# A change to a kernel

A Trainium2 kernel in raw Bass. Each change is traced through the code before it is run; then its result is given, and at the end why.

## The inputs

From the reference program:

~~~python
kernel_name = 'mk_cond_resid_d1_seqx_r4_586c96'
~~~

The reference program's inputs, by name, type and shape:

~~~text
x: float32 [128, 64, 1024]
cond_512: float32 [128, 128]
L0_cond_weights: float32 [4, 64, 64, 3]
L0_cond_biases: float32 [4, 64]
L0_cond_mod_w: float32 [4, 64, 128]
L0_cond_mod_b: float32 [4, 64]
~~~

## The kernel

This version passes the check below. Parts that the changes do not touch are left out, as marked.

~~~python
from contextlib import ExitStack
import concourse.bass as bass
from concourse import mybir
ALU = mybir.AluOpType
ACT = mybir.ActivationFunctionType
F32 = mybir.dt.float32
F32R = mybir.dt.float32r
B = 128
C = 64
NG = 4
NGR = B // NG
NC = NG * C
Q = 2
NQ = B // Q
L2 = 512
XW = L2 + 4
EC = 32
# ... lines 18 to 30 stand in the diff
    with ExitStack() as ctx:
        def sb(name, shape, dt=F32):
            return ctx.enter_context(nc.sbuf_tensor(name, shape, dt))
        def sem(name):
            return ctx.enter_context(nc.semaphore(name))
        X = sb("X", [128, XR, Q, XW])
# ... lines 37 to 55 stand in the diff
        B1l = sb("B1l", [128, 6, 2, C], F32R)
        B1dh = sb("B1dh", [128, 3, 2, C], F32R)
        B1dl = sb("B1dl", [128, 3, 2, C], F32R)
        Ch = sb("Ch", [128, 4, 128], F32R)
# ... lines 60 to 67 stand in the diff
        AA = sb("AA", [128, 4, B])
        DD = sb("DD", [128, 4, B])
        RR = sb("RR", [128, 4, B])
        tmp = sb("tmp", [128, 4, B])
        kt = sb("kt", [128, B])
        D10 = sb("D10", [128, B])
        D10c = sb("D10c", [128, B])
        D21 = sb("D21", [128, B])
        D32 = sb("D32", [128, B])
        inv3 = sb("inv3", [128, B])
# ... lines 78 to 104 stand in the diff
        pg = [psum(f"pg{i}") for i in range(NP)]
        pe_ = psum("pe")
        ps = psum("ps")
        s_in = {n: sem("i_" + n) for n in ("mwt", "st", "bb", "wt", "q3", "a2", "cw", "b1", "ed", "xe", "eye")}
        s_x = [sem(f"x{i}") for i in range(XR)]
        s_st = [sem(f"st{i}") for i in range(TR)]
        s_w = [sem("w0"), sem("w1")]
        s_xh, s_xl = sem("xh"), sem("xl")
        s_o, s_t, s_fin = sem("o"), sem("t"), sem("fin")
        s_c, s_ce = sem("c"), sem("ce")
        s_q3f, s_q3h, s_q3l = sem("q3f"), sem("q3h"), sem("q3l")
# ... lines 116 to 131 stand in the diff
            return eng.matmul(o, wl_, rh, start=False, stop=last)
        def lone_mm(eng, o, wh_, wl_, r, first, last):
            eng.matmul(o, wh_, r, start=first, stop=False)
            return eng.matmul(o, wl_, r, start=False, stop=last)
# ... lines 136 to 148 stand in the diff
        for c in range(1, B // EC):
            for k in range(4):
                edge_at[(EC // NG * c - 5 + k, 3)] = (c, k)
        lo, hi = slice(0, 64), slice(64, 128)
# ... lines 153 to 161 stand in the diff
            def load(n):
                if n >= XR:
                    sp.wait_ge(s_xl, n - XR + 1)
                sp.dma_start(X[:, n % XR], xin[n * Q:(n + 1) * Q].rearrange("b p k -> p b k")
                             ).then_inc(s_x[n % XR], 16)
            def store(n):
                sp.wait_ge(s_fin, n + 1)
# ... lines 169 to 201 stand in the diff
            for i in range(TR):
                sp.wait_ge(s_st[i], 16 * len(range(i, NQ, TR)))
        @block.tensor
        def _(pe):
            def conv(b):
                g, i = divmod(b, NG)
                n, q = divmod(b, Q)
# ... lines 209 to 246 stand in the diff
                    a_(o[0], 0, 0, True, True)
                    a_(o[1], 0, 1, True, False)
                    m = a_(o[1], 1, 0, False, True)
                elif u == 1:
                    m = a_(o[0], 1, 1, True, True)
                elif u == 2:
                    pe.wait_ge(s_q2h, 2 * g + 2)
                    pe.wait_ge(s_q2l, 2 * g + 2)
                    b_(o[0], 0, 0, True, False)
# ... lines 256 to 261 stand in the diff
                    b_(o[0], 2, 1, False, False)
                    b_(o[0], 2, 2, False, True)
                    m = b_(o[1], 3, 2, True, True)
                elif u == 4:
                    pe.wait_ge(s_gh, 2 * g + 1)
                    pe.wait_ge(s_gl, 3 * g + 1)
# ... lines 268 to 270 left out
                elif u == 5:
                    pe.wait_ge(s_gh, 2 * g + 2)
                    pe.wait_ge(s_gl, 3 * g + 3)
# ... lines 274 to 280 left out
            def edge(c, k):
                pe.wait_ge(s_ed, 5 * c + k + 1)
# ... lines 283 to 292 left out
                else:
                    for t in range(3):
                        m = pe.matmul(pe_[:, 0:4 * EC], E[:, 3, t, :], XB[:, :, t:t + 7:2], start=t == 0, stop=t == 2)
                m.then_inc(s_e, 1)
# ... lines 297 to 328 stand in the diff
                conv(b)
                if divmod(b, NG) in edge_at:
# ... lines 331 to 338 stand in the diff
            def x_high(n):
                act.wait_ge(s_x[n % XR], 16 * (n // XR + 1))
                if n >= XH:
                    act.wait_ge(s_o, Q * (n - XH + 1))
                act.copy(xh[:, n % XH], X[:, n % XR]).then_inc(s_xh, 1)
            def t_out(b):
# ... lines 345 to 348 left out
                act.activation(T[:, n % TR, b % Q], po[b % 2][:, :], ACT.Identity,
                               bias=cv[:, b:b + 1], scale=DD[:, 3, b:b + 1]).then_inc(s_t, 1)
            def q3_high(g):
                act.wait_ge(s_q3f, g + 1)
                if g:
                    act.wait_ge(s_c, cnt(g - 1, 1))
                act.copy(Q3h[:], Q3f[:]).then_inc(s_q3h, 1)
            def high(g, u):
                act.wait_ge(s_ce, cnt(g, u))
                if u < 2:
# ... lines 359 to 417 stand in the diff
                for x in units_of(b):
                    if x[1] != 5:
                        high(*x)
                if i == 3 and g + 3 < NGR:
                    q3_high(g + 3)
            t_out(B - 1)
# ... lines 424 to 497 stand in the diff
            low(1, 0)
# ... lines 499 to 506 stand in the diff
                    identity(g + 1)
                for x in units_of(b):
                    if x[1] < 4:
                        low(*x)
# ... lines 511 to 518 left out
        def _(dve):
            chain = [0]
            def link(ins):
                chain[0] += 1
                ins.then_inc(s_ch, 1)
                dve.wait_ge(s_ch, chain[0])
            def reached(ins):
                ins.then_inc(s_sc, 1)
            tt = dve.tensor_tensor
            bias = lambda l: BB[:, 0, l:l + 1]
            def x_low(n):
                dve.wait_ge(s_xh, n + 1)
                tt(xl[:, n % XH], X[:, n % XR], r32(xh[:, n % XH]), ALU.subtract).then_inc(s_xl, 1)
            def full(g, u):
# ... lines 533 to 570 stand in the diff
                if k == 0:
                    v = Y1[:, :, 0:7]
                    link(tt(v, pe_[:, 0:7 * EC].rearrange("p (b n) -> p b n", n=7), bc(b0z[:, cs], 7), ALU.add))
                    tt(ZE[lo, :, 1:8], v[lo], bc(D10[lo, cs], 7), ALU.mult)
                    tt(ZE[hi, :, 0:7], v[hi], bc(D10[hi, cs], 7), ALU.mult).then_inc(s_ed, 1)
                elif k == 1:
# ... lines 577 to 591 left out
                    m.then_inc(s_ed, 1)
                elif k == 2:
                    v = Y1[:, :, 0:10]
                    link(tt(v, pe_[:, 0:10 * EC].rearrange("p (b n) -> p b n", n=10), bc(DD[:, 2, cs], 10), ALU.mult))
                    for h, o in ((lo, 2), (hi, 0)):
                        m = dve.tensor_scalar(HH[h, :, o:o + 10], v[h], BB[h, 0, 2:3], None, ALU.add)
                    link(m)
# ... lines 599 to 605 stand in the diff
                    link(tt(v, pe_[:, 0:4 * EC].rearrange("p (b n) -> p b n", n=4), bc(DD[:, 3, cs], 4), ALU.mult))
                    for h, n, x in ((lo, 0, 1), (hi, 2, 4)):
                        for r, d in ((0, lo), (1, hi)):
# ... lines 609 to 611 left out
                    m.then_inc(s_ed, 1)
            def newton(l):
                link(tt(tmp[:, l], RR[:, l], RR[:, l], ALU.mult))
                link(tt(tmp[:, l], tmp[:, l], AA[:, l], ALU.mult))
# ... lines 616 to 704 stand in the diff
                if b % Q == 0 and b // Q + 2 < NQ:
# ... lines 706 to 715 stand in the diff
                    if k == 3 and c + 1 < B // EC:
                        edge_in(c + 1)
def layouts(x, cond_512, w, bia, mw, mb):
    import numpy as np
    f = np.float32
    B, C, L = x.shape
    xp = np.zeros((B, C, L + 8), f); xp[:, :, 4:L + 4] = x
    xin = np.ascontiguousarray(xp.reshape(B, C, L // 2 + 4, 2).transpose(0, 3, 1, 2)).reshape(B, 128, L // 2 + 4)
    xe = np.concatenate([xp[:, :, 3:12], xp[:, :, L - 4:L + 5]], axis=1).transpose(1, 0, 2)
    cw = np.zeros((2, C, 4, 2, C), f)
    for d in range(2):
        for r in range(2):
            for h in range(2):
                t = 2 * d + h - r
                if 0 <= t < 3: cw[r, :, d, h, :] = w[0, :, :, t]
                if 2 * d + h < 3: cw[r, :, 2 + d, h, :] = w[0, :, :, 2 * d + h]
    a2 = np.zeros((2, C, 8, C), f)
    for s in range(4):
        a2[:, :, 4 + s, :] = w[2, :, :, min(s, 2)]
# ... lines 735 to 744 stand in the diff
            q3[r, :, p, :] = w[3, :, :, min(2 * p + r, 2)].T
    ed = np.zeros((2, C, 4, 3, 2, C), f)
    for s in range(2):
# ... lines 748 to 759 stand in the diff
def kernel(x, cond_512, L0_cond_weights, L0_cond_biases, L0_cond_mod_w, L0_cond_mod_b):
    import numpy as np
    import concourse.bacc as bacc
# ... lines 763 to 773 left out
~~~

## The check

Each version is built for the chip and then run in the instruction-level simulator with its race detector on. The run must end, and the outputs must be finite and agree with the reference within bounds. A version can fail by a data race, a semaphore race, a deadlock, NaN or inf, wrong values, a read of memory that it has not written, or a refusal by the build. The simulator fills memory that was never written with NaN and refuses most reads of bytes that still belong to an earlier tile. The race detector takes semaphore waits and drains, with what follows from them, as order. Queue order serves between TensorE's matmuls and transposes, except in the row-tile case below; on another engine it does not order a compute instruction's write after an earlier compute instruction's read, whatever the distance. It also counts as data races, when nothing orders them, two engines on one PSUM bank and 32-partition quadrant, reads included; two matmuls from different row tiles of one tiling mode into one bank and quadrant; and two Pool instructions in which different Q7 cores both read or both write the same 16 partitions, the cores being counted from each operand's start partition. A wait on an engine's compute instruction covers its earlier compute instructions. Most reads of SBUF or PSUM bytes last written under another tensor's name are refused, padding included.

## Change 1, to the kernel above

~~~diff
--- before.py
+++ after.py
@@ -18,13 +18,15 @@
 XR = 4
 XH = 3
 TR = 3
-NP = 3
+NP = 4
+ND = 2
 EPS = 1e-8 * (C * 9)
-PROLOGUE = [(0, 0), (0, 1), (0, 2), (0, 3), (1, 0), (1, 1), (0, 4), (0, 5), (0, 6), (1, 2), (1, 3)]
-SLOTS = [[(1, 4), (2, 0), (2, 1)], [(1, 5), (1, 6)], [(2, 2)], [(2, 3)]]
+PROLOGUE = [(0, 0), (0, 1), (0, 2), (0, 3), (1, 0), (1, 1), (0, 4), (0, 5), (0, 6)]
+FIRST = [[(1, 2), (1, 3)], [(1, 4), (1, 5), (1, 6)], [(2, 0), (2, 1)], [(2, 2), (2, 3)]]
+SLOTS = [[(1, 4), (1, 5), (1, 6)], [(2, 0), (2, 1)], [(2, 2)], [(2, 3)]]
 def units_of(b):
     g, i = divmod(b, NG)
-    return [(g + d, u) for d, u in SLOTS[i] if g + d < NGR]
+    return [(g + d, u) for d, u in (SLOTS if g else FIRST)[i] if g + d < NGR]
 ORDER = PROLOGUE + [x for b in range(B) for x in units_of(b)]
 PLACE = {x: n for n, x in enumerate(ORDER)}
 def build(nc, xin, xe, cw, a2, b1, q3, ed, wt, mwt, bb, st, eye, out):
@@ -37,19 +39,18 @@
         xh = sb("xh", [128, XH, Q, XW], F32R)
         xl = sb("xl", [128, XH, Q, XW], F32R)
         T = sb("T", [128, TR, Q, L2])
-        Wf = sb("Wf", [128, 5, NC])
-        Wh = sb("Wh", [128, 2, 5 * NG, 2, C], F32R)
-        Wl = sb("Wl", [128, 2, 5 * NG, 2, C], F32R)
-        Gf = sb("Gf", [128, 4, NC])
-        Gh = sb("Gh", [128, 4, NC], F32R)
-        Gl = sb("Gl", [128, 3, NC], F32R)
-        Q2f = sb("Q2f", [128, 3, NC])
-        Q2h = sb("Q2h", [128, 3, NC], F32R)
-        Q2l = sb("Q2l", [128, 2, NC], F32R)
-        Q3f = sb("Q3f", [128, 2, NC])
-        Q3h = sb("Q3h", [128, 2, NC], F32R)
-        Q3l = sb("Q3l", [128, NC], F32R)
-        ID = sb("ID", [128, NC])
+        Wf = sb("Wf", [128, 2, 5, 128])
+        W = sb("W", [128, 2, 5, 2, 2, 2, 128], F32R)
+        Gf = sb("Gf", [128, 2, 4, 128])
+        Gh = sb("Gh", [128, 2, 4, 128], F32R)
+        Gl = sb("Gl", [128, 2, 3, 128], F32R)
+        Q2f = sb("Q2f", [128, 2, 3, 128])
+        Q2h = sb("Q2h", [128, 2, 3, 128], F32R)
+        Q2l = sb("Q2l", [128, 2, 2, 128], F32R)
+        Q3f = sb("Q3f", [128, 2, 2, 128])
+        Q3h = sb("Q3h", [128, 2, 2, 128], F32R)
+        Q3l = sb("Q3l", [128, 2, 128], F32R)
+        ID = sb("ID", [128, 2, 128])
         A2h = sb("A2h", [128, 512], F32R)
         A2l = sb("A2l", [128, 512], F32R)
         B1h = sb("B1h", [128, 6, 2, C], F32R)
@@ -60,8 +61,6 @@
         Cl = sb("Cl", [128, 4, 128], F32R)
         q3s = sb("q3s", [128, 2, C])
         E = sb("E", [128, 4, 3, 128])
-        MW = sb("MW", [128, 4, 128])
-        ST = sb("ST", [128, B])
         BB = sb("BB", [128, 2, 4])
         EYE = sb("EYE", [128, C])
         S = sb("S", [128, 4, B])
@@ -78,27 +77,28 @@
         b0z = sb("b0z", [128, B])
         cv = sb("cv", [128, B])
         one = sb("one", [128, 1])
+        A2f = sb("A2f", [128, 512])
+        Cf = sb("Cf", [128, 4, 128])
         XE = sb("XE", [128, B, 9])
         EP = sb("EP", [128, B, 4])
-        XS = sb("XS", [128, EC, 9])
         ZE = sb("ZE", [128, EC, 8])
         Y = sb("Y", [128, EC, 14])
         U = sb("U", [128, EC, 12])
         HH = sb("HH", [128, EC, 12])
-        XB = sb("XB", [128, EC, 9])
-        Y1 = sb("Y1", [128, EC, 13])
-        Y2 = sb("Y2", [128, EC, 12]); PAD = sb("PAD", [128, 4900])
-        WSM1 = sb("WSM1", [64, 2, C])
         b1s = sb("b1s", [128, 14, C])
-        A2f = sb("A2f", [128, 512])
-        Cf = sb("Cf", [128, 4, 128])
         Tw = T[0:64].rearrange("p s q k -> p (s q k)")
-        WT = Tw[:, 0:1536].rearrange("p (l t m) -> p l t m", l=4, t=3)
-        SQ = Tw[:, 1536:3072].rearrange("p (l t m) -> p l t m", l=4, t=3)
-        WSQ = X[0:64, XR - 1, 0, 0:512].rearrange("p (l m) -> p l m", l=4)
-        WSM = X[0:64, XR - 1, 1, 0:256].rearrange("p (l m) -> p l m", l=2)
-        b1p = Wf[:].rearrange("p v n -> p (v n)")
-        b1w = b1s[:].rearrange("p s i -> p (s i)")
+        WT = Tw[:, 0:768].rearrange("p (l t m) -> p l t m", l=4, t=3)
+        SQ = Tw[:, 768:2304].rearrange("p (l t m) -> p l t m", l=4, t=3)
+        flat = lambda t, a, e: t[:].rearrange("p a b -> p (a b)")[:, a:e]
+        flat3 = lambda t, a, e: t[:].rearrange("p a v b -> p (a v b)")[:, a:e]
+        MW = flat3(Gf, 0, 512).rearrange("p (l m) -> p l m", l=4)
+        ST = flat3(Gf, 512, 512 + B)
+        b1p = flat3(Wf, 0, 14 * C)
+        b1w = flat(b1s, 0, 14 * C)
+        XS = flat(b1s, 0, 9 * EC).rearrange("p (b n) -> p b n", n=9)
+        XB = flat(b1s, 9 * EC, 18 * EC).rearrange("p (b n) -> p b n", n=9)
+        Y1 = flat(AA, 0, 13 * EC).rearrange("p (b n) -> p b n", n=13)
+        Y2 = flat(RR, 0, 12 * EC).rearrange("p (b n) -> p b n", n=12)
         def psum(name):
             return ctx.enter_context(nc.psum_tensor(name, [128, 512], F32))
         po = [psum("po0"), psum("po1")]
@@ -116,16 +116,16 @@
         s_q2h, s_q2l, s_gh, s_gl, s_wh, s_wl = (sem(n) for n in ("q2h", "q2l", "gh", "gl", "wh", "wl"))
         s_id = sem("id")
         s_e, s_ed = sem("e"), sem("ed")
-        s_a2 = sem("a2l")
-        s_pp, s_ch, s_one, s_ms, s_sq, s_sc, s_k0, s_b1 = (
-            sem(n) for n in ("pp", "ch", "one", "ms", "sq", "sc", "k0", "b1"))
-        SC_SQ2, SC_A2, SC_SQ, SC_A, SC_D, SC_K1, SC_K2, SC_K3, SC_CV = range(1, 10)
-        K_A2, K_C, K_B1, K_B1D = 1, 2, 4, 8
+        s_a2, s_cl, s_b1d = sem("a2l"), sem("cl"), sem("b1d")
+        s_pp, s_ch, s_one, s_ms, s_sq, s_ss, s_sc, s_k0, s_b1, s_bs = (
+            sem(n) for n in ("pp", "ch", "one", "ms", "sq", "ss", "sc", "k0", "b1", "bs"))
+        SC_S, SC_SQ2, SC_A2, SC_D32, SC_A, SC_K1, SC_D, SC_K2, SC_K3, SC_CV = range(1, 11)
+        K_A2, K_C, K_B1, K_B1D = 1, 2, 3, 4
         r32 = lambda ap: ap.bitcast(F32)
         def bc(ap, n):
             return ap.unsqueeze(2).to_broadcast([ap.shape[0], ap.shape[1], n])
-        def bc2(ap, v, n):
-            return ap.unsqueeze(1).unsqueeze(3).to_broadcast([ap.shape[0], v, ap.shape[1], n])
+        def bc2(ap, n):
+            return ap.rearrange("p (a b) -> p a b", a=2).unsqueeze(2).to_broadcast([ap.shape[0], 2, n * C, 2])
         def split_mm(eng, o, wh_, wl_, rh, rl, first, last):
             eng.matmul(o, wh_, rh, start=first, stop=False)
             eng.matmul(o, wh_, rl, start=False, stop=False)
@@ -136,13 +136,12 @@
         def lone_low(eng, h, f):
             return eng.tensor_tensor(h, f, r32(h), ALU.subtract)
         gs = lambda ap, g: ap[:, g * NG:(g + 1) * NG]
-        v3 = lambda ap, v: ap.rearrange("p (v b o) -> p v b o", v=v, b=NG)
-        v4 = lambda ap: ap.rearrange("p v (b o) -> p v b o", b=NG)
-        def wv(t, g, v):
-            if t is Wf:
-                return t[:, v].rearrange("p v (b o) -> p (v b) o", b=NG)
-            return t[:, g % 2, v.start * NG:v.stop * NG, 0, :]
+        bank = lambda ap, v: ap[:, 0:256 * v].rearrange("p (a v m) -> p a v m", a=2, v=v)
+        cols = lambda ap: ap.rearrange("p a (m b) -> p a m b", b=2) if len(ap.shape) == 3 else ap.rearrange(
+            "p a v (m b) -> p a (v m) b", b=2)
         cnt = lambda g, u: PLACE[g, u] + 1
+        q3b = lambda: q3s[:].rearrange("p v o -> p (v o)").unsqueeze(2).to_broadcast([128, 2 * C, 2])
+        q3d = lambda g, a: D32[:, g * NG + 2 * a:g * NG + 2 * a + 2].unsqueeze(1).to_broadcast([128, 2 * C, 2])
         edge_at = {}
         for k in range(4):
             edge_at[(0, k)] = (0, k)
@@ -153,9 +152,9 @@
         block = ctx.enter_context(nc.Block())
         @block.sync
         def _(sp):
-            for n, dst, src in (("mwt", MW[:], mwt.rearrange("p (l m) -> p l m", l=4)),
+            for n, dst, src in (("mwt", MW, mwt.rearrange("p (l m) -> p l m", l=4)),
+                                ("b1", b1w[:, 2 * C:6 * C], b1),
                                 ("bb", BB[:], bb.rearrange("p (k l) -> p k l", k=2)),
-                                ("b1", b1w, b1),
                                 ("q3", q3s[:], q3.rearrange("p (k o) -> p k o", k=2)),
                                 ("eye", EYE[:], eye)):
                 sp.dma_start(dst, src).then_inc(s_in[n], 16)
@@ -169,33 +168,28 @@
                 sp.dma_start(out[n * Q:(n + 1) * Q].rearrange("b p k -> p b k"), T[:, n % TR]
                              ).then_inc(s_st[n % TR], 16)
             def cross(g, part):
+                w = r32(W[:, g % 2])
+                a, e = (0, 2) if part == 0 else (2, 5)
+                f = min(e, 4)
                 sp.wait_ge(s_wh, 2 * g + part + 1)
                 sp.wait_ge(s_wl, 2 * g + part + 1)
-                a, e = (0, 2) if part == 0 else (2, 5)
-                f = min(e, 4)
-                for t in (Wh, Wl):
-                    w = r32(t[:, g % 2])
-                    sp.dma_start(w[hi, a * NG:e * NG, 1, :], w[lo, a * NG:e * NG, 0, :]).then_inc(s_w[g % 2], 16)
-                    sp.dma_start(w[lo, (a + 1) * NG:(f + 1) * NG, 1, :], w[hi, a * NG:f * NG, 0, :]
-                                 ).then_inc(s_w[g % 2], 16)
-            for n in range(XR - 1):
+                sp.dma_start(w[hi, a:e, :, :, 1], w[lo, a:e, :, :, 0]).then_inc(s_w[g % 2], 16)
+                sp.dma_start(w[lo, a + 1:f + 1, :, :, 1], w[hi, a:f, :, :, 0]).then_inc(s_w[g % 2], 16)
+            for n in range(XR):
                 load(n)
             sp.dma_start(XE[:], xe).then_inc(s_in["xe"], 16)
             cross(0, 0)
             cross(0, 1)
-            sp.wait_ge(s_sc, SC_CV)
-            load(XR - 1)
             for g in range(NGR):
                 n = NG // Q * g
                 if n + XR < NQ:
                     load(n + XR)
-                if g + 1 < NGR:
-                    cross(g + 1, 0)
                 if n:
                     store(n - 1)
                 if n + 1 + XR < NQ:
                     load(n + 1 + XR)
                 if g + 1 < NGR:
+                    cross(g + 1, 0)
                     cross(g + 1, 1)
                 store(n)
             store(NQ - 1)
@@ -209,38 +203,38 @@
                 if i == 0:
                     pe.wait_ge(s_wh, 2 * g + 2)
                     pe.wait_ge(s_wl, 2 * g + 2)
-                    pe.wait_ge(s_w[g % 2], 8 * 16 * (g // 2 + 1))
+                    pe.wait_ge(s_w[g % 2], 2 * 16 * ND * (g // 2 + 1))
                 if q == 0:
                     pe.wait_ge(s_xh, n + 1)
                     pe.wait_ge(s_xl, n + 1)
                 if b >= 2:
                     pe.wait_ge(s_t, b - 1)
                 for j in range(5):
-                    w = [t[:, g % 2, j * NG + i].rearrange("p r o -> p (r o)") for t in (Wh, Wl)]
+                    w = [W[:, g % 2, j, t, i // 2].rearrange("p r (o b) -> p (r o) b", b=2)[:, :, i % 2] for t in range(2)]
                     m = split_mm(pe, po[b % 2][:, :], w[0], w[1], xh[:, n % XH, q, j:j + L2], xl[:, n % XH, q, j:j + L2],
                                  j == 0, j == 4)
                 m.then_inc(s_o, 1)
             def unit(g, u):
                 n = PLACE[g, u]
-                o = [pg[n % NP][:, 0:NC], pg[n % NP][:, NC:2 * NC]]
+                o = [bank(pg[n % NP], 1)[:, :, 0]] if u in (1, 6) else [bank(pg[n % NP], 2)[:, :, v] for v in range(2)]
                 if n >= NP:
                     pe.wait_ge(s_ce, n - NP + 1)
                 def a_(o, p, d, first, last):
                     w = [t[:, 256 * p + 128 * d:256 * p + 128 * d + 128] for t in (A2h, A2l)]
                     if p == 0:
-                        return split_mm(pe, o, *w, Q3h[:, 0, :], Q3l[:], first, last)
-                    return lone_mm(pe, o, *w, Q3h[:, 1, :], first, last)
+                        return split_mm(pe, o, *w, Q3h[:, :, 0], Q3l[:], first, last)
+                    return lone_mm(pe, o, *w, Q3h[:, :, 1], first, last)
                 def b_(o, v, p, first, last):
                     if p < 2:
                         w = [t[:, 2 * v - p + 1].rearrange("p r i -> p (r i)") for t in (B1h, B1l)]
-                        return split_mm(pe, o, *w, Q2h[:, p, :], Q2l[:, p, :], first, last)
+                        return split_mm(pe, o, *w, Q2h[:, :, p], Q2l[:, :, p], first, last)
                     w = [t[:, v - 1].rearrange("p r i -> p (r i)") for t in (B1dh, B1dl)]
-                    return lone_mm(pe, o, *w, Q2h[:, 2, :], first, last)
+                    return lone_mm(pe, o, *w, Q2h[:, :, 2], first, last)
                 def c_(o, v, p, first, last):
                     d = v - p
                     if p < 3:
-                        return split_mm(pe, o, Ch[:, d, :], Cl[:, d, :], Gh[:, p, :], Gl[:, p, :], first, last)
-                    return lone_mm(pe, o, Ch[:, 2 + d, :], Cl[:, 2 + d, :], Gh[:, 3, :], first, last)
+                        return split_mm(pe, o, Ch[:, d, :], Cl[:, d, :], Gh[:, :, p], Gl[:, :, p], first, last)
+                    return lone_mm(pe, o, Ch[:, 2 + d, :], Cl[:, 2 + d, :], Gh[:, :, 3], first, last)
                 if u == 0:
                     pe.wait_ge(s_q3h, g + 1)
                     pe.wait_ge(s_q3l, 2 * g + 2)
@@ -256,6 +250,8 @@
                     b_(o[0], 0, 1, False, True)
                     b_(o[1], 1, 0, True, False)
                     b_(o[1], 1, 1, False, False)
+                    if g == 0:
+                        pe.wait_ge(s_b1d, 1)
                     m = b_(o[1], 1, 2, False, True)
                 elif u == 3:
                     b_(o[0], 2, 0, True, False)
@@ -297,32 +293,40 @@
             for n in ("mwt", "st"):
                 pe.wait_ge(s_in[n], 16)
             for l in range(4):
-                m = pe.matmul(ps[:, l * 128:l * 128 + 128], MW[:, l, :], ST[:, :], start=True, stop=True)
+                m = pe.matmul(ps[:, l * 128:l * 128 + 128], MW[:, l, :], ST, start=True, stop=True)
             m.then_inc(s_pp, 1)
+            def energy(l):
+                o = pe_[:, 0:128] if l == 2 else ps[:, l * 128:l * 128 + 128]
+                for t in range(3):
+                    m = pe.matmul(o, SQ[:, l, t], tmp[0:64, l, :], start=t == 0, stop=t == 2)
+                return m
+            pe.wait_ge(s_sq, 1)
             pe.wait_ge(s_sc, SC_SQ2)
-            pe.matmul(ps[:, 256:384], WSQ[:, 2, :], tmp[0:64, 2, :], start=True, stop=True).then_inc(s_pp, 1)
-            pe.wait_ge(s_sc, SC_SQ)
+            energy(2).then_inc(s_pp, 1)
+            pe.wait_ge(s_sq, 2)
+            pe.wait_ge(s_ss, 1)
             for l in (0, 1, 3):
-                m = pe.matmul(ps[:, l * 128:l * 128 + 128], WSQ[:, l, :], tmp[0:64, l, :], start=True, stop=True)
+                m = energy(l)
             m.then_inc(s_pp, 1)
             pe.wait_ge(s_a2, 1)
             for x in PROLOGUE[:2]:
                 unit(*x)
-            pe.wait_ge(s_b1, 8)
+            pe.wait_ge(s_b1, 1)
             for x in PROLOGUE[2:6]:
                 unit(*x)
-            pe.wait_ge(s_sc, SC_D)
+            pe.wait_ge(s_in["ed"], 16)
+            pe.wait_ge(s_sc, SC_K1)
+            for t in range(3):
+                m = pe.matmul(pe_[0:64, 0:128], E[0:64, 1, t, 0:64], tmp[0:64, 0, :], start=t == 0, stop=t == 2)
+            m.then_inc(s_pp, 1)
+            pe.wait_ge(s_cl, 1)
             for x in PROLOGUE[6:9]:
                 unit(*x)
-            pe.wait_ge(s_sc, SC_K1)
-            pe.matmul(pe_[:, 0:128], WSM1[:].rearrange("p r i -> p (r i)"), tmp[0:64, 0, :], start=True, stop=True
-                      ).then_inc(s_pp, 1)
-            for x in PROLOGUE[9:]:
-                unit(*x)
-            pe.wait_ge(s_sc, SC_K2)
-            pe.matmul(pe_[:, 0:128], WSM[:, 0, :], tmp[0:64, 1, :], start=True, stop=True).then_inc(s_pp, 1)
-            pe.wait_ge(s_sc, SC_K3)
-            pe.matmul(pe_[:, 0:128], WSM[:, 1, :], tmp[0:64, 3, :], start=True, stop=True).then_inc(s_pp, 1)
+            for l, k, at in ((2, 1, SC_K2), (3, 3, SC_K3)):
+                pe.wait_ge(s_sc, at)
+                for t in range(3):
+                    m = pe.matmul(pe_[0:64, 0:128], WT[:, l, t], tmp[0:64, k, :], start=t == 0, stop=t == 2)
+                m.then_inc(s_pp, 1)
             for b in range(B):
                 for x in units_of(b):
                     unit(*x)
@@ -331,8 +335,7 @@
                     edge(*edge_at[divmod(b, NG)])
         @block.scalar
         def _(act):
-            for n, dst, src in (("st", ST[:], st),
-                                ("wt", WT, wt.rearrange("p (l t m) -> p l t m", l=4, t=3)),
+            for n, dst, src in (("st", ST, st), ("wt", WT, wt.rearrange("p (l t m) -> p l t m", l=4, t=3)),
                                 ("a2", A2f[:], a2), ("cw", Cf[:], cw.rearrange("p (d m) -> p d m", d=4)),
                                 ("ed", E[:], ed.rearrange("p (l t m) -> p l t m", l=4, t=3))):
                 act.dma_start(dst, src).then_inc(s_in[n], 16)
@@ -359,59 +362,66 @@
                     v = slice(0, 2) if u == 0 else slice(2, 3)
                     if g:
                         act.wait_ge(s_c, cnt(g - 1, 3))
-                    act.copy(Q2h[:, v], Q2f[:, v]).then_inc(s_q2h, 1)
+                    act.copy(Q2h[:, :, v], Q2f[:, :, v]).then_inc(s_q2h, 1)
                 elif u < 4:
                     v = slice(0, 2) if u == 2 else slice(2, 4)
                     if g:
                         act.wait_ge(s_c, cnt(g - 1, 6))
-                    act.copy(Gh[:, v], Gf[:, v]).then_inc(s_gh, 1)
+                    act.copy(Gh[:, :, v], Gf[:, :, v]).then_inc(s_gh, 1)
                 else:
                     v = slice(0, 2) if u == 4 else slice(2, 5)
                     if g >= 2:
                         act.wait_ge(s_o, NG * (g - 1))
-                    act.copy(wv(Wh, g, v), wv(Wf, g, v)).then_inc(s_wh, 1)
+                    act.copy(W[:, g % 2, v, 0, :, 0].rearrange("p v a m -> p a v m"), Wf[:, :, v]).then_inc(s_wh, 1)
             act.wait_ge(s_one, 1)
             act.activation(one[:], one[:], ACT.Sqrt)
             act.wait_ge(s_in["wt"], 16)
-            act.activation(SQ[:, 0:2], WT[:, 0:2], ACT.Square)
-            act.activation(SQ[:, 3], WT[:, 3], ACT.Square).then_inc(s_sq, 1)
+            twice = lambda l: WT[:, l].unsqueeze(2).to_broadcast([64, 3, 2, C])
+            pairs = lambda l: SQ[:, l].rearrange("p t (d m) -> p t d m", d=2)
+            act.activation(pairs(2), twice(2), ACT.Square).then_inc(s_sq, 1)
             act.wait_ge(s_in["a2"], 16)
             act.copy(A2h[:], A2f[:]).then_inc(s_k0, 1)
+            for l in (0, 1):
+                act.activation(pairs(l), twice(l), ACT.Square)
+            act.activation(pairs(3), twice(3), ACT.Square).then_inc(s_sq, 1)
+            act.wait_ge(s_sc, SC_S)
+            act.activation(tmp[:, 0:2], S[:, 0:2], ACT.Square)
+            act.activation(tmp[:, 3], S[:, 3], ACT.Square).then_inc(s_ss, 1)
+            act.wait_ge(s_sc, SC_A2)
+            act.activation(RR[:, 2, :], AA[:, 2, :], ACT.Sqrt).then_inc(s_ss, 1)
             act.wait_ge(s_in["cw"], 16)
             act.copy(Ch[:], Cf[:]).then_inc(s_k0, 1)
-            act.wait_ge(s_sc, SC_A2)
-            act.activation(RR[:, 2, :], AA[:, 2, :], ACT.Sqrt).then_inc(s_sq, 1)
             q3_high(0)
             act.wait_ge(s_sc, SC_A)
             act.activation(RR[:, 0:2, :], AA[:, 0:2, :], ACT.Sqrt)
-            act.activation(RR[:, 3, :], AA[:, 3, :], ACT.Sqrt).then_inc(s_sq, 1)
-            act.wait_ge(s_b1, 6)
-            for h in range(2):
-                act.copy(B1h[:, :, h, :], b1s[:, 2 * h:2 * h + 11:2, :]).then_inc(s_k0, 1)
-            for h in range(2):
-                for r in range(2):
-                    a, p = 2 + 2 * h + r, slice(64 * r, 64 * r + 64)
-                    act.copy(B1dh[p, 0:2, h, :], b1s[p, a:a + 5:4, :])
-                    act.copy(B1dh[p, 2, h, :], b1s[p, 10 + r, :]).then_inc(s_k0, 1)
+            act.activation(RR[:, 3, :], AA[:, 3, :], ACT.Sqrt).then_inc(s_ss, 1)
+            act.wait_ge(s_bs, 6)
+            act.copy(B1h[:, :, 0, :], b1s[:, 0:11:2, :])
+            act.copy(B1h[:, :, 1, :], b1s[:, 2:13:2, :]).then_inc(s_k0, 1)
             high(0, 0)
             high(0, 1)
+            for r in range(2):
+                p = slice(64 * r, 64 * r + 64)
+                for h in range(2):
+                    a = 2 + 2 * h + r
+                    act.copy(B1dh[p, 0:2, h, :], b1s[p, a:a + 5:4, :])
+                m = act.copy(B1dh[p, 2, :, :], b1s[p, 10 + r, :].unsqueeze(1).to_broadcast([64, 2, C]))
+            m.then_inc(s_k0, 1)
+            q3_high(1)
             x_high(0)
             high(0, 2)
-            q3_high(1)
             high(0, 3)
             high(1, 0)
             high(1, 1)
             high(0, 4)
             high(0, 6)
             x_high(1)
-            high(1, 2)
-            high(1, 3)
             q3_high(2)
             for b in range(B):
                 g, i = divmod(b, NG)
-                if b == 0:
+                if b == 1:
                     act.wait_ge(s_sc, SC_CV)
-                else:
+                if b:
                     t_out(b - 1)
                 if b % Q == 0 and b // Q + 2 < NQ:
                     x_high(b // Q + 2)
@@ -424,74 +434,64 @@
         @block.gpsimd
         def _(pool):
             pool.memset(one[:], 1.0).then_inc(s_one, 1)
+            pool.memset(b1w[:, 0:2 * C], 0.0)
+            pool.memset(b1w[:, 6 * C:14 * C], 0.0)
+            pool.memset(b1p, 0.0).then_inc(s_ms, 1)
             for d in range(2):
-                pool.memset(r32(Wh[0:64, d, 0:NG, 1, :]), 0.0)
-                pool.memset(r32(Wl[0:64, d, 0:NG, 1, :]), 0.0)
-            pool.memset(b1p[:, 0:14 * C], 0.0)
+                pool.memset(r32(W[lo, d, 0, :, :, 1]), 0.0)
             for t in (ZE, Y, U, HH):
-                last = pool.memset(t[:], 0.0)
-            last.then_inc(s_ms, 1)
-            pool.wait_ge(s_ms, 1)
-            pool.wait_ge(s_in["b1"], 16)
-            src, dst = b1w, b1p
-            for n in range(1, 7):
-                a, e = 2 * C, (6 + n) * C
-                pool.tensor_tensor(dst[:, a:e], src[:, a:e], src[:, a - C:e - C], ALU.add).then_inc(s_b1, 1)
-                pool.wait_ge(s_b1, n)
-                src, dst = dst, src
-            pool.wait_ge(s_k0, K_B1)
-            for h in range(2):
-                m = pool.tensor_tensor(B1l[:, :, h, :], b1s[:, 2 * h:2 * h + 11:2, :], r32(B1h[:, :, h, :]),
-                                       ALU.subtract)
-            m.then_inc(s_b1, 1)
+                m = pool.memset(t[:], 0.0)
+            m.then_inc(s_ms, 1)
+            pool.wait_ge(s_ms, 2)
             def q3_full(g):
                 if g:
                     pool.wait_ge(s_q3h, g)
                     pool.wait_ge(s_q3l, 2 * g)
-                pool.tensor_tensor(v4(Q3f[:]), q3s[:].unsqueeze(2).to_broadcast([128, 2, NG, C]),
-                                   bc2(gs(D32, g), 2, C), ALU.mult).then_inc(s_q3f, 1)
+                for a in range(2):
+                    m = pool.tensor_tensor(Q3f[:, a].rearrange("p v (o b) -> p (v o) b", b=2), q3b(), q3d(g, a), ALU.mult)
+                m.then_inc(s_q3f, 1)
             def q3_low(g):
                 pool.wait_ge(s_q3h, g + 1)
-                pool.tensor_tensor(Q3l[:], Q3f[:, 0, :], r32(Q3h[:, 0, :]), ALU.subtract).then_inc(s_q3l, 1)
+                pool.tensor_tensor(Q3l[:], Q3f[:, :, 0], r32(Q3h[:, :, 0]), ALU.subtract).then_inc(s_q3l, 1)
                 pool.wait_ge(s_q3l, 2 * g + 1)
-                lone_low(pool, Q3h[64:128, 1, :], Q3f[64:128, 1, :]).then_inc(s_q3l, 1)
+                lone_low(pool, Q3h[hi, :, 1], Q3f[hi, :, 1]).then_inc(s_q3l, 1)
                 pool.wait_ge(s_q3l, 2 * g + 2)
             def low(g, u):
                 if u == 0:
                     pool.wait_ge(s_q2h, 2 * g + 1)
-                    pool.tensor_tensor(Q2l[:], Q2f[:, 0:2], r32(Q2h[:, 0:2]), ALU.subtract).then_inc(s_q2l, 1)
+                    pool.tensor_tensor(Q2l[:], Q2f[:, :, 0:2], r32(Q2h[:, :, 0:2]), ALU.subtract).then_inc(s_q2l, 1)
                 elif u == 1:
                     pool.wait_ge(s_q2h, 2 * g + 2)
                     pool.wait_ge(s_q2l, 2 * g + 1)
-                    lone_low(pool, Q2h[64:128, 2, :], Q2f[64:128, 2, :]).then_inc(s_q2l, 1)
+                    lone_low(pool, Q2h[hi, :, 2], Q2f[hi, :, 2]).then_inc(s_q2l, 1)
                     pool.wait_ge(s_q2l, 2 * g + 2)
                 elif u == 2:
                     pool.wait_ge(s_gh, 2 * g + 1)
-                    pool.tensor_tensor(Gl[:, 0:2], Gf[:, 0:2], r32(Gh[:, 0:2]), ALU.subtract).then_inc(s_gl, 1)
+                    pool.tensor_tensor(Gl[:, :, 0:2], Gf[:, :, 0:2], r32(Gh[:, :, 0:2]), ALU.subtract).then_inc(s_gl, 1)
                 elif u == 3:
                     pool.wait_ge(s_gh, 2 * g + 2)
-                    pool.tensor_tensor(Gl[:, 2], Gf[:, 2], r32(Gh[:, 2]), ALU.subtract).then_inc(s_gl, 1)
+                    pool.tensor_tensor(Gl[:, :, 2], Gf[:, :, 2], r32(Gh[:, :, 2]), ALU.subtract).then_inc(s_gl, 1)
                     pool.wait_ge(s_gl, 3 * g + 2)
-                    lone_low(pool, Gh[64:128, 3, :], Gf[64:128, 3, :]).then_inc(s_gl, 1)
+                    lone_low(pool, Gh[hi, :, 3], Gf[hi, :, 3]).then_inc(s_gl, 1)
                     pool.wait_ge(s_gl, 3 * g + 3)
             def identity(g):
                 if g:
                     pool.wait_ge(s_ce, cnt(g - 1, 5))
-                pool.tensor_tensor(ID[:].rearrange("p (b o) -> p b o", b=NG), EYE[:].unsqueeze(1).to_broadcast([128, NG, C]),
-                                   bc(inv3[:, g * NG:(g + 1) * NG], C), ALU.mult).then_inc(s_id, 1)
+                pool.tensor_tensor(cols(ID[:]), EYE[:].unsqueeze(1).unsqueeze(3).to_broadcast([128, 2, C, 2]),
+                                   bc2(gs(inv3, g), 1), ALU.mult).then_inc(s_id, 1)
             def finish(n):
                 pool.wait_ge(s_t, Q * (n + 1))
                 pool.wait_ge(s_ed, 5 * (n * Q // EC) + 5)
                 e = T[:, n % TR, :, :]
                 pool.tensor_copy(e[:, :, 0:2], EP[:, n * Q:(n + 1) * Q, 0:2])
                 pool.tensor_copy(e[:, :, L2 - 2:L2], EP[:, n * Q:(n + 1) * Q, 2:4]).then_inc(s_fin, 1)
-            q3_low(0)
-            low(0, 0)
-            low(0, 1)
+            pool.wait_ge(s_k0, K_B1)
+            for h in range(2):
+                m = pool.tensor_tensor(B1l[:, :, h, :], b1s[:, 2 * h:2 * h + 11:2, :], r32(B1h[:, :, h, :]), ALU.subtract)
+            m.then_inc(s_b1, 1)
             q3_full(1)
             q3_low(1)
-            low(0, 2)
-            low(0, 3)
+            pool.tensor_tensor(Cl[:], Cf[:], r32(Ch[:]), ALU.subtract).then_inc(s_cl, 1)
             pool.wait_ge(s_sc, SC_D)
             pool.wait_ge(s_in["eye"], 16)
             identity(0)
@@ -499,8 +499,6 @@
             low(1, 1)
             q3_full(2)
             q3_low(2)
-            low(1, 2)
-            low(1, 3)
             for b in range(B):
                 g, i = divmod(b, NG)
                 if i == 0 and g + 1 < NGR:
@@ -533,38 +531,38 @@
                 n = PLACE[g, u]
                 dve.wait_ge(s_c, n + 1)
                 src = pg[n % NP]
-                two, lone = v3(src[:, :], 2), v3(src[:, 0:NC], 1)
                 if u < 2:
                     if g:
                         dve.wait_ge(s_q2h, 2 * g - 1 + u)
                         dve.wait_ge(s_q2l, 2 * g - 1 + u)
                     if u == 0:
-                        m = tt(v4(Q2f[:, 0:2]), two, bc2(gs(D21, g), 2, C), ALU.mult)
+                        m = tt(cols(Q2f[:, :, 0:2]), cols(bank(src, 2)), bc2(gs(D21, g), 2), ALU.mult)
                     else:
-                        m = tt(v4(Q2f[:, 2:3]), lone, bc2(gs(D21, g), 1, C), ALU.mult)
+                        m = tt(cols(Q2f[:, :, 2]), cols(bank(src, 1)), bc2(gs(D21, g), 1), ALU.mult)
                 elif u < 4:
                     if g:
                         dve.wait_ge(s_gh, 2 * g - 3 + u)
                         dve.wait_ge(s_gl, 3 * g - 2 if u == 2 else 3 * g)
-                    m = tt(v4(Gf[:, 2 * u - 4:2 * u - 2]), two, bc2(gs(D10c, g), 2, C), ALU.mult)
+                    m = tt(cols(Gf[:, :, 2 * u - 4:2 * u - 2]), cols(bank(src, 2)), bc2(gs(D10c, g), 2), ALU.mult)
                 elif u < 6:
                     if g:
                         dve.wait_ge(s_wh, 2 * g - 5 + u)
-                    m = tt(v4(Wf[:, 2 * u - 8:2 * u - 6]), two, bc2(gs(S[:, 0], g), 2, C), ALU.mult)
+                    m = tt(cols(Wf[:, :, 2 * u - 8:2 * u - 6]), cols(bank(src, 2)), bc2(gs(S[:, 0], g), 2), ALU.mult)
                     if u == 5:
                         link(m)
                         dve.wait_ge(s_id, g + 1)
-                        m = tt(Wf[0:64, 2], Wf[0:64, 2], ID[0:64], ALU.add)
+                        m = tt(Wf[lo, :, 2], Wf[lo, :, 2], ID[lo], ALU.add)
                 else:
-                    m = tt(v4(Wf[:, 4:5]), lone, bc2(gs(S[:, 0], g), 1, C), ALU.mult)
+                    m = tt(cols(Wf[:, :, 4]), cols(bank(src, 1)), bc2(gs(S[:, 0], g), 1), ALU.mult)
                 m.then_inc(s_ce, 1)
             def w_low(g, part):
                 v = slice(0, 2) if part == 0 else slice(2, 5)
                 dve.wait_ge(s_wh, 2 * g + part + 1)
-                tt(wv(Wl, g, v), wv(Wf, g, v), r32(wv(Wh, g, v)), ALU.subtract).then_inc(s_wl, 1)
+                w = [W[:, g % 2, v, t, :, 0].rearrange("p v a m -> p a v m") for t in range(2)]
+                tt(w[1], Wf[:, :, v], r32(w[0]), ALU.subtract).then_inc(s_wl, 1)
             def edge_in(c):
                 cs = slice(c * EC, (c + 1) * EC)
-                tt(XS[:], XE[:, cs, :], bc(S[:, 0, cs], 9), ALU.mult).then_inc(s_ed, 1)
+                tt(XS, XE[:, cs, :], bc(S[:, 0, cs], 9), ALU.mult).then_inc(s_ed, 1)
             def edge(c, k):
                 cs = slice(c * EC, (c + 1) * EC)
                 dve.wait_ge(s_e, 4 * c + k + 1)
@@ -599,7 +597,7 @@
                     link(tt(Y1[:, :, 0:11], HH[:, :, 1:12], HH[:, :, 0:11], ALU.add))
                     link(tt(Y2[:, :, 0:10], Y1[:, :, 1:11], Y1[:, :, 0:10], ALU.add))
                     link(tt(Y1[:, :, 0:9], Y2[:, :, 1:10], Y2[:, :, 0:9], ALU.add))
-                    dve.scalar_tensor_tensor(out=XB[:], in0=Y1[:, :, 0:9], scalar=0.125, in1=bc(S[:, 3, cs], 9),
+                    dve.scalar_tensor_tensor(out=XB, in0=Y1[:, :, 0:9], scalar=0.125, in1=bc(S[:, 3, cs], 9),
                                              op0=ALU.mult, op1=ALU.mult).then_inc(s_ed, 1)
                 else:
                     v = Y1[:, :, 0:4]
@@ -616,89 +614,102 @@
                 link(dve.tensor_scalar(tmp[:, l], tmp[:, l], -0.5, 1.5, ALU.mult, ALU.add))
                 link(tt(DD[:, l], tmp[:, l], RR[:, l], ALU.mult))
             psv = ps[:, :].rearrange("p (l b) -> p l b", l=4)
-            dve.wait_ge(s_in["wt"], 16)
-            link(tt(SQ[:, 2], WT[:, 2], WT[:, 2], ALU.mult))
-            link(tt(WSQ[:, 2, :], SQ[:, 2, 0], SQ[:, 2, 1], ALU.add))
-            tt(WSQ[:, 2, :], WSQ[:, 2, :], SQ[:, 2, 2], ALU.add)
+            bsum = [b1w, b1p, 0]
+            def static_sums(k):
+                for _ in range(k):
+                    src, dst, n = bsum
+                    a, e = 2 * C, (7 + n) * C
+                    tt(dst[:, a:e], src[:, a:e], src[:, a - C:e - C], ALU.add).then_inc(s_bs, 1)
+                    dve.wait_ge(s_bs, n + 1)
+                    bsum[:] = dst, src, n + 1
+            dve.wait_ge(s_in["b1"], 16)
+            dve.wait_ge(s_ms, 1)
+            static_sums(3)
             dve.wait_ge(s_in["bb"], 16)
             dve.wait_ge(s_pp, 1)
-            link(tt(S[:], psv, bc(BB[:, 1, :], B), ALU.add))
+            reached(tt(S[:], psv, bc(BB[:, 1, :], B), ALU.add))
+            dve.wait_ge(s_sc, SC_S)
             reached(tt(tmp[:, 2], S[:, 2], S[:, 2], ALU.mult))
-            tt(tmp[:, 0:2], S[:, 0:2], S[:, 0:2], ALU.mult)
-            tt(tmp[:, 3], S[:, 3], S[:, 3], ALU.mult)
+            tt(D21[:], S[:, 1], S[:, 2], ALU.mult)
+            static_sums(1)
             dve.wait_ge(s_pp, 2)
-            reached(dve.tensor_scalar(AA[:, 2], psv[:, 2], EPS, None, ALU.add))
-            dve.wait_ge(s_sq, 1)
-            tt(WSQ[:, 0:2], SQ[:, 0:2, 0], SQ[:, 0:2, 1], ALU.add)
-            link(tt(WSQ[:, 3], SQ[:, 3, 0], SQ[:, 3, 1], ALU.add))
-            tt(WSQ[:, 0:2], WSQ[:, 0:2], SQ[:, 0:2, 2], ALU.add)
-            reached(tt(WSQ[:, 3], WSQ[:, 3], SQ[:, 3, 2], ALU.add))
-            dve.wait_ge(s_sq, 2)
+            reached(dve.tensor_scalar(AA[:, 2], pe_[:, 0:128], EPS, None, ALU.add))
+            dve.wait_ge(s_k0, K_A2)
+            tt(A2l[:], A2f[:], r32(A2h[:]), ALU.subtract).then_inc(s_a2, 1)
+            dve.wait_ge(s_ss, 2)
             link(dve.reciprocal(RR[:, 2], RR[:, 2]))
             newton(slice(2, 3))
-            link(tt(D32[:], DD[:, 2], S[:, 3], ALU.mult))
+            reached(tt(D32[:], DD[:, 2], S[:, 3], ALU.mult))
+            dve.wait_ge(s_sc, SC_D32)
             dve.wait_ge(s_in["q3"], 16)
-            tt(v4(Q3f[:]), q3s[:].unsqueeze(2).to_broadcast([128, 2, NG, C]), bc2(gs(D32, 0), 2, C), ALU.mult
-               ).then_inc(s_q3f, 1)
-            dve.wait_ge(s_k0, K_C)
-            tt(A2l[:], A2f[:], r32(A2h[:]), ALU.subtract).then_inc(s_a2, 1)
-            tt(Cl[:], Cf[:], r32(Ch[:]), ALU.subtract)
-            link(tt(D21[:], S[:, 1], S[:, 2], ALU.mult))
+            for a in range(2):
+                m = tt(Q3f[:, a].rearrange("p v (o b) -> p (v o) b", b=2), q3b(), q3d(0, a), ALU.mult)
+            m.then_inc(s_q3f, 1)
             dve.wait_ge(s_pp, 3)
             dve.tensor_scalar(AA[:, 0:2], psv[:, 0:2], EPS, None, ALU.add)
             reached(dve.tensor_scalar(AA[:, 3], psv[:, 3], EPS, None, ALU.add))
+            dve.wait_ge(s_q3h, 1)
+            tt(Q3l[:], Q3f[:, :, 0], r32(Q3h[:, :, 0]), ALU.subtract).then_inc(s_q3l, 1)
+            lone_low(dve, Q3h[hi, :, 1], Q3f[hi, :, 1]).then_inc(s_q3l, 1)
+            static_sums(2)
             full(0, 0)
             full(0, 1)
+            dve.wait_ge(s_q2h, 1)
+            tt(Q2l[:], Q2f[:, :, 0:2], r32(Q2h[:, :, 0:2]), ALU.subtract).then_inc(s_q2l, 1)
+            dve.wait_ge(s_q2h, 2)
+            lone_low(dve, Q2h[hi, :, 2], Q2f[hi, :, 2]).then_inc(s_q2l, 1)
             dve.wait_ge(s_k0, K_B1D)
-            for h in range(2):
-                for r in range(2):
-                    a, p = 2 + 2 * h + r, slice(64 * r, 64 * r + 64)
+            for r in range(2):
+                p = slice(64 * r, 64 * r + 64)
+                for h in range(2):
+                    a = 2 + 2 * h + r
                     tt(B1dl[p, 0:2, h, :], b1s[p, a:a + 5:4, :], r32(B1dh[p, 0:2, h, :]), ALU.subtract)
-                    m = tt(B1dl[p, 2, h, :], b1s[p, 10 + r, :], r32(B1dh[p, 2, h, :]), ALU.subtract)
-            m.then_inc(s_b1, 1)
-            dve.wait_ge(s_sq, 3)
-            link(dve.reciprocal(RR[:], RR[:]))
+                m = tt(B1dl[p, 2, :, :], b1s[p, 10 + r, :].unsqueeze(1).to_broadcast([64, 2, C]), r32(B1dh[p, 2, :, :]),
+                       ALU.subtract)
+            m.then_inc(s_b1d, 1)
+            dve.wait_ge(s_ss, 3)
+            link(dve.reciprocal(RR[:, 0:2], RR[:, 0:2]))
             newton(slice(0, 2))
-            link(dve.scalar_tensor_tensor(out=D10c[:], in0=DD[:, 0], scalar=1.0 / 32.0, in1=DD[:, 1],
-                                          op0=ALU.mult, op1=ALU.mult))
+            dve.tensor_scalar(tmp[:, 0], DD[:, 1], bias(0), None, ALU.mult)
+            reached(dve.scalar_tensor_tensor(out=D10c[:], in0=DD[:, 0], scalar=1.0 / 32.0, in1=DD[:, 1],
+                                             op0=ALU.mult, op1=ALU.mult))
+            dve.wait_ge(s_sc, SC_K1)
             full(0, 2)
+            full(0, 3)
+            dve.wait_ge(s_gh, 1)
+            tt(Gl[:, :, 0:2], Gf[:, :, 0:2], r32(Gh[:, :, 0:2]), ALU.subtract).then_inc(s_gl, 1)
+            dve.wait_ge(s_gh, 2)
+            tt(Gl[:, :, 2], Gf[:, :, 2], r32(Gh[:, :, 2]), ALU.subtract).then_inc(s_gl, 1)
+            lone_low(dve, Gh[hi, :, 3], Gf[hi, :, 3]).then_inc(s_gl, 1)
+            link(dve.reciprocal(RR[:, 3], RR[:, 3]))
             newton(slice(3, 4))
             reached(tt(inv3[:], AA[:, 3], DD[:, 3], ALU.mult))
-            full(0, 3)
             full(1, 0)
             full(1, 1)
-            x_low(0)
+            dve.tensor_scalar(tmp[:, 1], S[:, 2], bias(1), 2.0, ALU.mult, ALU.mult)
+            dve.wait_ge(s_pp, 4)
+            link(tt(kt[lo], pe_[0:64, 0:128], D21[lo], ALU.mult))
+            reached(tt(tmp[lo, 1], tmp[lo, 1], kt[lo], ALU.add))
             full(0, 4)
             w_low(0, 0)
             full(0, 5)
             full(0, 6)
             w_low(0, 1)
-            dve.wait_ge(s_in["ed"], 16)
-            w1 = lambda t: E[0:64, 1, t, 0:64].unsqueeze(1).to_broadcast([64, 2, C])
-            link(tt(WSM1[:], w1(0), w1(1), ALU.add))
-            tt(WSM1[:], WSM1[:], w1(2), ALU.add)
-            link(tt(WSM, WT[:, 2:4, 0], WT[:, 2:4, 1], ALU.add))
-            tt(WSM, WSM, WT[:, 2:4, 2], ALU.add)
-            reached(dve.tensor_scalar(tmp[:, 0], DD[:, 1], bias(0), None, ALU.mult))
-            full(1, 2)
-            full(1, 3)
-            dve.tensor_scalar(tmp[:, 1], S[:, 2], bias(1), 2.0, ALU.mult, ALU.mult)
-            dve.wait_ge(s_pp, 4)
-            link(tt(kt[:], pe_[:, 0:128], D21[:], ALU.mult))
-            reached(tt(tmp[:, 1], tmp[:, 1], kt[:], ALU.add))
-            x_low(1)
+            x_low(0)
+            dve.wait_ge(s_pp, 5)
+            link(tt(kt[lo], pe_[0:64, 0:128], DD[lo, 2, :], ALU.mult))
+            link(dve.tensor_scalar(kt[lo], kt[lo], BB[lo, 0, 2:3], None, ALU.add))
+            reached(tt(tmp[lo, 3], kt[lo], S[lo, 3, :], ALU.mult))
             link(tt(b0z[:], AA[:, 0], DD[:, 0], ALU.mult))
             tt(D10[:], DD[:, 0], DD[:, 1], ALU.mult)
             dve.tensor_scalar(b0z[:], b0z[:], bias(0), None, ALU.mult)
-            dve.wait_ge(s_pp, 5)
-            link(tt(kt[:], pe_[:, 0:128], DD[:, 2, :], ALU.mult))
-            link(dve.tensor_scalar(kt[:], kt[:], bias(2), None, ALU.add))
-            reached(tt(tmp[:, 3], kt[:], S[:, 3, :], ALU.mult))
             dve.wait_ge(s_pp, 6)
-            link(tt(cv[:], pe_[:, 0:128], DD[:, 3, :], ALU.mult))
-            reached(dve.tensor_scalar(cv[:], cv[:], bias(3), None, ALU.add))
+            link(tt(cv[lo], pe_[0:64, 0:128], DD[lo, 3, :], ALU.mult))
+            link(dve.tensor_scalar(cv[lo], cv[lo], BB[lo, 0, 3:4], None, ALU.add))
+            reached(dve.tensor_copy(cv[hi], cv[lo]))
+            x_low(1)
             dve.wait_ge(s_in["xe"], 16)
-            dve.wait_ge(s_ms, 1)
+            dve.wait_ge(s_ms, 2)
             edge_in(0)
             for b in range(B):
                 g, i = divmod(b, NG)
@@ -706,10 +717,9 @@
                     x_low(b // Q + 2)
                 for x in units_of(b):
                     full(*x)
-                if i == 0 and g + 1 < NGR:
-                    w_low(g + 1, 0)
-                if i == 1 and g + 1 < NGR:
-                    w_low(g + 1, 1)
+                if (x := units_of(b)) and x[0][1] == 4:
+                    w_low(x[0][0], 0)
+                    w_low(x[0][0], 1)
                 if (g, i) in edge_at:
                     c, k = edge_at[g, i]
                     edge(c, k)
@@ -735,10 +745,10 @@
     for s in range(4):
         for r in range(2):
             if 0 <= s - r < 3: a2[r, :, s, :] = w[2, :, :, s - r]
-    b1 = np.zeros((2, C, 14, C), f)
-    for s in range(-2, 12):
+    b1 = np.zeros((2, C, 4, C), f)
+    for s in range(4):
         for r in range(2):
-            if 0 <= s - r < 3: b1[r, :, s + 2, :] = w[1, :, :, 2 - (s - r)].T
+            if 0 <= s - r < 3: b1[r, :, s, :] = w[1, :, :, 2 - (s - r)].T
     q3 = np.zeros((2, C, 2, C), f)
     for p in range(2):
         for r in range(2):
@@ -748,12 +758,11 @@
         ed[s, :, :, :, s, :] = w.transpose(2, 0, 3, 1)
         ed[s, :, 1, :, s, :] = w[1].transpose(0, 2, 1)
     wt = w.transpose(2, 0, 3, 1)
-    wt = np.stack([wt, wt], axis=3)
     mwt = np.stack([mw.transpose(2, 0, 1)] * 2, axis=2)
     bb = np.stack([bia.T, mb.T], axis=1)
     bb = np.concatenate([bb, bb], axis=0)
-    out = dict(xin=xin, xe=xe, cw=cw.reshape(128, 512), a2=a2.reshape(128, 512), b1=b1.reshape(128, 14 * 64),
-               q3=q3.reshape(128, 128), ed=ed.reshape(128, 12 * 128), wt=wt.reshape(64, 12 * 128),
+    out = dict(xin=xin, xe=xe, cw=cw.reshape(128, 512), a2=a2.reshape(128, 512), b1=b1.reshape(128, 4 * 64),
+               q3=q3.reshape(128, 128), ed=ed.reshape(128, 12 * 128), wt=wt.reshape(64, 12 * 64),
                mwt=mwt.reshape(128, 512), bb=bb.reshape(128, 8), st=cond_512.T, eye=np.eye(128, C, dtype=f))
     return {k: np.ascontiguousarray(v) for k, v in out.items()}
 _ORDER = ["xin", "xe", "cw", "a2", "b1", "q3", "ed", "wt", "mwt", "bb", "st", "eye"]
~~~

### Trace

1. Hunks in order.
- Constants: NP 4, ND 2, new `FIRST`/`SLOTS`.
- SBUF: `W` replaces `Wh`/`Wl`. G, Q2, Q3 and ID get layout `[a, v, 128]`. `MW`, `ST`, `XS`, `XB`, `Y1`, `Y2` become views; `PAD` goes.
- Semaphores: `s_cl`, `s_b1d`, `s_ss`, `s_bs` added; SC and K renumbered.
- SP: crosses use two DMAs, and `X` slot 3 loads early.
- PE: new output views and three-tap energies.
- ACT: squares and new order.
- Pool: b1 sums removed, first lows moved out.
- DVE: takes those, new prologue, `w_low` pair per group.
- Host: smaller `b1` and `wt`.

2. Space. `W` holds 2·5·2·2·2·128 = 10240 floats, the same as Wh plus Wl. `PAD` (19600 B) and several tiles go, so SBUF shrinks. PSUM: po 2 + pg 4 + pe + ps = 8 banks, exactly the eight there are.

3. Views. MW and ST take Gf columns 0–639 of 1024. b1p takes 896 of Wf's 1280. XS and XB take 576 of b1s's 896. Y1 takes 416 and Y2 384 of 512. Each view stays under its tensor's own name. Does `full(0,2)` overwrite MW early? DVE passed `wait_ge(s_pp, 1)` first, so PE's reads are over.

4. XS over b1s: are all readers done at `edge_in(0)`? ACT's reads are covered by `s_k0` 4. Pool's B1l read feeds `s_b1`, which PE awaits before unit (0,2), and DVE awaits that unit's `s_c`. DVE's own reads lie before later links. Y1 over AA: the last AA read is the linked b0z op.

5. Shapes. `bank(src,2)` is [128,2,2,128]; `cols` gives [128,2,128,2], where v stride 128 = 64·2 merges. `bc2` gives [128,2,n·64,2]. q3b and q3d are both [128,128,2]. The conv weight `(r o) b` merges since r stride 128 = 64·2, giving 128 columns of step 2. Sample is 2a+b, with i//2 and i%2 agreeing. Every operand has at most three free dims.

6. Matmul groups. o[0] closes before o[1] opens in each printed unit, so a `start` that clears the bank's bits loses no open sum. The energies in ps also run one after another, each in its own columns.

7. Static sums. The host's nonzero b1 slots were 2..5, now DMA'd at 2C:6C; Pool zeroes 0:2C, 6C:14C and all of b1p, then `s_ms` 1. With n = 0..5, e = 7C..12C, as before; the sixth result lands in b1w. Each step waits on `s_bs`; total 6 = ACT's wait.

8. Counters. `reached` order: S 1, tmp2 2, AA2 3, D32 4, AA 5, D10c 6, inv3 7, tmp1 8, tmp3 9, cv 10. These match SC. s_k0: A2h 1, Ch 2, B1h 3, B1dh 4. s_ss: squares 1, RR2 2, rest 3. s_w: two crosses of two DMAs, 64 per group, equal to 2·16·ND.

9. Energies. Is tmp square-safe? ACT writes 0, 1, 3 after SC_S; DVE writes 2; PE waits `s_sq` and SC_SQ2 or `s_ss`. newton(2) overwrites tmp2 after `s_pp` 2, and newton(0:2) after `s_pp` 3. Bank pe_: energy(2), then the AA2 read, then K1 behind SC_K1; K2 and K3 stand behind SC_K2 and SC_K3, each incremented after DVE's read. The edge matmul stands behind `s_ed`, after cv.

10. WT and SQ lie in T. `t_out(0)` now runs at b = 1 after SC_CV; PE's last WT read is s_pp 6, before it. cv[hi] copies the linked cv[lo].

11. Shared semaphores. s_q3l: DVE gives 1 and 2, and Pool's `q3_full(1)` waits for 2 before its own. s_q2l and s_gl: Pool increments only after s_q2h 3 or s_gh 3, which follow DVE's full(1,·) behind its own increments. No wait can mix them.

12. Prologue order. PE units (0,0),(0,1) need q3h 1 and q3l 2, both ahead of DVE's full(0,0). Unit (0,2) needs s_b1 1 and s_b1d 1; DVE makes B1dl after K_B1D, which ACT gives after high(0,1). Unit (1,0) needs q3l 4: Pool does q3_full(1) after s_b1, and ACT's q3_high(1) precedes high(0,2). K1 needs SC_K1, given before full(0,2); DVE reads it at pp 4, after full(1,1). Unit (0,4) needs s_cl, after q3_low(1). full(0,5) needs s_id 1, behind SC_D, given before full(1,0). DVE's full order equals PROLOGUE. No cycle shows.

13. Conv zeros. `W[lo, d, 0, :, :, 1]` is Pool's memset; PE's `s_b1` wait covers it. Cross writes lo 1:3 and 3:5, hi 0:2 and 2:5, so all of r = 1 is filled.

14. Loop. b=0: (1,2),(1,3); b=1: (1,4..6) and both w_low; b=2: (2,0),(2,1); b=3: (2,2),(2,3); b=4: (2,4..6). Each unit occurs once. high(2,4) waits s_o 4, and convs 0–3 are issued before. Last group: units empty, and the walrus test is false.

15. DVE's Wf read in w_low(2,1) at b=4 against its write in full(3,5) at b=8: ordered? full(3,0)'s `s_ce` follows w_low; ACT's high(3,0), then unit (3,2), then DVE's `s_c` wait close it.

16. SP at g=0: load(4), load(5) need s_xl 2, then cross(1,·), which needs b=1 work, then store(0). At g=1 load(7) needs s_xl 4 from b=2, and cross(2,·) needs b=4 work, wanted by conv(8). It advances.

17. Pool `finish(0)` waits s_ed 5, which DVE gives in edge(0,3) at b=3, after full(2,3). That needs low(2,0) and low(2,1), which moved to Pool's b=2. A finish(0) placed at Pool's b=1 would block for ever; placed after b=2's lows it would not. The placing lines are left out. t_out(1) itself runs on ACT only at b=2, which fits a call at b=2 or later.

18. Pool partition starts: the `hi` operations keep waits on both sides (`s_q3l` 2g+1 and 2g+2, likewise q2l and gl), and the new memsets start at 0. Cross-core access stays ordered.

19. Weighing: no fault follows from the printed lines. The riskiest new access is XS over b1s, closed by `dve.wait_ge(s_k0, K_B1D)` and PE's `s_b1` wait. The residual risk is the unseen place of `finish`, which could hang, and the step-2 float32r weights, on which the Trainium skill does not give a limit for this case. The version is expected to pass.

Verdict before the run: it passes the check (chance of passing: 77 in 100).

### Result

The version passed the check. It also gave the right result on a Trainium2 chip.

## Why change 1 passed

A near version failed with a data race:

~~~text
PsumBankConflict: PSUM bank conflict (core 0): PE WRITE(ps) and the earlier DVE READ(ps) both use PSUM bank 7, partitions 0-31, and nothing orders them: the earlier instruction is DVE instruction #8 and engine PE is only synchronized with DVE instructions through #5.
Prior Instruction I-7456 : DVE TensorScalarPtr wait:S[pp]>=2 out=[dt.float32@AA_set+256:[[512, 128], [1, 128]]] in=[dt.float32@ps_set+256:[[512, 128], [1, 128]], 0.00000576] op0=AluOpType.add reverse0=False op1=AluOpType.bypass reverse1=False apply_transpose=False is_tensor_scalar_addr=False is_scalar_tensor_tensor=False is_tensor_tensor_scan=False negate_second_output=False  update:S[sc]++1
[cut]
~~~

From that version to this one:

~~~diff
--- before.py
+++ after.py
@@ -117,5 +117,5 @@
         s_id = sem("id")
         s_e, s_ed = sem("e"), sem("ed")
-        s_a2, s_cl = sem("a2l"), sem("cl")
+        s_a2, s_cl, s_b1d = sem("a2l"), sem("cl"), sem("b1d")
         s_pp, s_ch, s_one, s_ms, s_sq, s_ss, s_sc, s_k0, s_b1, s_bs = (
             sem(n) for n in ("pp", "ch", "one", "ms", "sq", "ss", "sc", "k0", "b1", "bs"))
@@ -252,5 +252,5 @@
                     b_(o[1], 1, 1, False, False)
                     if g == 0:
-                        pe.wait_ge(s_b1, 2)
+                        pe.wait_ge(s_b1d, 1)
                     m = b_(o[1], 1, 2, False, True)
                 elif u == 3:
@@ -297,6 +297,7 @@
             m.then_inc(s_pp, 1)
             def energy(l):
+                o = pe_[:, 0:128] if l == 2 else ps[:, l * 128:l * 128 + 128]
                 for t in range(3):
-                    m = pe.matmul(ps[:, l * 128:l * 128 + 128], SQ[:, l, t], tmp[0:64, l, :], start=t == 0, stop=t == 2)
+                    m = pe.matmul(o, SQ[:, l, t], tmp[0:64, l, :], start=t == 0, stop=t == 2)
                 return m
             pe.wait_ge(s_sq, 1)
@@ -633,5 +634,5 @@
             static_sums(1)
             dve.wait_ge(s_pp, 2)
-            reached(dve.tensor_scalar(AA[:, 2], psv[:, 2], EPS, None, ALU.add))
+            reached(dve.tensor_scalar(AA[:, 2], pe_[:, 0:128], EPS, None, ALU.add))
             dve.wait_ge(s_k0, K_A2)
             tt(A2l[:], A2f[:], r32(A2h[:]), ALU.subtract).then_inc(s_a2, 1)
@@ -666,5 +667,5 @@
                 m = tt(B1dl[p, 2, :, :], b1s[p, 10 + r, :].unsqueeze(1).to_broadcast([64, 2, C]), r32(B1dh[p, 2, :, :]),
                        ALU.subtract)
-            m.then_inc(s_b1, 1)
+            m.then_inc(s_b1d, 1)
             dve.wait_ge(s_ss, 3)
             link(dve.reciprocal(RR[:, 0:2], RR[:, 0:2]))
~~~

The place easiest to break is the `ps` bank in PE's prologue. DVE adds EPS to the layer-2 energy after `s_pp` 2. PE then runs `for l in (0, 1, 3)` into `ps` behind `s_sq` 2 and `s_ss` 1. Neither wait follows DVE's read: `s_ss` 1 comes from ACT after `SC_S`.

In the near version that energy lay in `ps` and DVE read `psv[:, 2]`. The message names this pair: "PE WRITE(ps) and the earlier DVE READ(ps)" on bank 7. The columns differ, but the rule in the check and in the Trainium skill's PSUM page goes by bank and quadrant.

Here `o = pe_[:, 0:128] if l == 2` and `dve.tensor_scalar(AA[:, 2], pe_[:, 0:128], ...)` put the read in another bank. The next PE write to `pe_` stands behind `SC_K1`, which DVE gives after that read. DVE's earlier read of `ps` for S is closed by `SC_SQ2`, given after `dve.wait_ge(s_sc, SC_S)`.

The new `s_b1d` keeps DVE's increment off Pool's `s_b1`. With one semaphore, either engine's increment could likely meet `pe.wait_ge(s_b1, 1)`; the message does not show this.

The trace in hindsight. The forecast was right. Step 9 came nearest to the deciding place. It orders energy(2), the AA2 read and K1 in `pe_`, which recounts correctly. It does not say that PE may write `ps` while DVE reads that energy, nor that this is why `pe_` is used. Step 12 names `s_b1` and `s_b1d` without asking why they are two.



Step 17 rested on left-out lines for the place of `finish`; the pass settles that it does not block. Step 19's doubt about float32r weights read at a stride of two is settled for this kernel by the right result on the chip.

To carry over. When a prologue lets PE write one part of a PSUM bank while another part of it waits to be read, check that PE's wait follows that read, since disjoint columns do not help. Where there is no such wait, check that the reader waits for PE's later writes to the bank, or that the early result lies in another bank or quadrant and that the next write there follows the read.
